# A change to a kernel

A Trainium2 kernel in Tile. Each change is traced through the code before it is run; then its result is given, and at the end why.

## The inputs

The reference program's inputs, by name, type and shape:

~~~text
L0_attn_x: float32 [16, 256, 128]
L0_attn_ln_g: float32 [128]
L0_attn_ln_b: float32 [128]
L0_attn_w_qkv: float32 [1024, 128]
L0_attn_w_out: float32 [128, 512]
L0_ffn_router_w: float32 [128, 8]
L0_ffn_router_b: float32 [8]
L0_ffn_sw1: float32 [128, 256]
L0_ffn_sb1: float32 [256]
L0_ffn_sw2: float32 [256, 128]
L0_ffn_sb2: float32 [128]
L0_ffn_rw1: float32 [8, 128, 256]
L0_ffn_rb1: float32 [8, 256]
L0_ffn_rw2: float32 [8, 256, 128]
L0_ffn_rb2: float32 [8, 128]
L1_attn_ln_w: float32 [128]
L1_attn_ln_b: float32 [128]
L1_attn_uv_w: float32 [640, 128]
L1_attn_uv_b: float32 [640]
L1_attn_gamma: float32 [2, 128]
L1_attn_beta: float32 [2, 128]
L1_attn_w: float32 [127]
L1_attn_o_w: float32 [128, 256]
L1_attn_o_b: float32 [128]
L1_ffn_gate_w: float32 [32, 128]
L1_ffn_gate_bias: float32 [32]
L1_ffn_expert_gate: float32 [32, 64, 128]
L1_ffn_expert_up: float32 [32, 64, 128]
L1_ffn_expert_down: float32 [32, 128, 64]
L1_ffn_shared_gate: float32 [128, 128]
L1_ffn_shared_up: float32 [128, 128]
L1_ffn_shared_down: float32 [128, 128]
~~~

## The kernel

This version passes the check below.

~~~python
import math
from contextlib import ExitStack
import numpy as np
import concourse.bass as bass
import concourse.tile as tile
from concourse import mybir
from concourse.masks import make_identity
from concourse._compat import with_exitstack
F32 = mybir.dt.float32
AF = mybir.ActivationFunctionType
ALU = mybir.AluOpType
AX = mybir.AxisListType
PSUM = bass.MemoryType.PSUM
P = 128
B, N, D = 16, 256, 128
T = B * N
G = 512
NG = T // G
NC = G // P
HEADS, DH = 8, 64
E0, H0 = 8, 256
E1, I1 = 32, 64
NGRP = 4
GE = E1 // NGRP
EPS = 1e-5
NEG = -3.4028234663852886e38
TAKEN = -(2.0 ** 127)
ROUTED = 2.5
VEC = {}
for _n, _k in (("ln_g", 1), ("ln_b", 1), ("sb1", 2), ("sb2", 1), ("rb1", 16), ("ln_w1", 1), ("ln_b1", 1),
               ("ub", 2), ("bb", 1), ("bsb", 1), ("g", 2), ("gs", 2), ("be", 2), ("bes", 2), ("ob", 1)):
    VEC[_n] = (sum(k for _, k in VEC.values()), _k)
NVEC = sum(k for _, k in VEC.values())
@with_exitstack
def two_layers(ctx: ExitStack, tc: tile.TileContext, a: dict, out: bass.AP):
    nc = tc.nc
    x_d = a["x"]
    const = ctx.enter_context(tc.tile_pool(name="const", bufs=1))
    keep = ctx.enter_context(tc.tile_pool(name="keep", bufs=NG + 1))
    small = ctx.enter_context(tc.tile_pool(name="small", bufs=4))
    ps = ctx.enter_context(tc.tile_pool(name="ps", bufs=6, space=PSUM))
    pacc = ctx.enter_context(tc.tile_pool(name="pacc", bufs=2, space=PSUM))
    def mm_tile(name):
        return ps.tile([P, G], F32, tag="mm", name=name)
    def acc_tile(name):
        return pacc.tile([P, G], F32, tag="acc", name=name)
    def load(name, shape, src=None, eng=None, pool=const):
        t = pool.tile(shape, F32, tag=name, name=name)
        (eng or nc.scalar).dma_start(out=t, in_=a[name] if src is None else src)
        return t
    xs = []
    for g in range(NG):
        xg = const.tile([P, NC, D], F32, tag=f"x{g}", name=f"x{g}")
        xs.append(xg)
    x_r = x_d.rearrange("(g c p) d -> g p c d", p=P, c=NC)
    nc.sync.dma_start(out=xs[0], in_=x_r[0])
    vec = load("vec", [P, NVEC])
    first = ExitStack()
    w_a = first.enter_context(tc.tile_pool(name="w_a", bufs=1))
    wv = load("wv", [P, 512], pool=w_a)
    wqk = load("wqk", [P, 512], pool=w_a)
    wqks = load("wqks", [P, 512], pool=w_a)
    cosq = load("cosq", [P, N], pool=w_a, eng=nc.sync)
    sinq = load("sinq", [P, N], pool=w_a, eng=nc.sync)
    cosk = load("cosk", [P, N], pool=w_a, eng=nc.sync)
    sink = load("sink", [P, N], pool=w_a, eng=nc.sync)
    mask = load("mask", [P, 2, N], pool=w_a, eng=nc.sync)
    wo = load("wo", [P, 4, D], pool=w_a)
    rtw = load("rtw", [P, E0])
    rtb = load("rtb", [P, NC, E0], src=a["rtb"].partition_broadcast(P))
    tie0 = load("tie0", [P, E0 * E0], src=a["tie0"].partition_broadcast(P))
    for g in range(1, NG):
        nc.sync.dma_start(out=xs[g], in_=x_r[g])
    sw1 = load("sw1", [P, H0])
    sw2 = load("sw2", [P, 2, D])
    rw1 = load("rw1", [P, E0, H0])
    rw2 = load("rw2", [P, 2 * E0, D])
    rb2 = load("rb2", [E0, D])
    sel0 = load("sel0", [E0, E0, P])
    gtw = load("gtw", [P, E1])
    gtb = load("gtb", [P, NC, E1], src=a["gtb"].partition_broadcast(P))
    tieg = load("tieg", [P, NGRP * NGRP], src=a["tieg"].partition_broadcast(P))
    def col(name, i=0):
        at = VEC[name][0] + i
        return vec[:, at : at + 1]
    ident = const.tile([P, P], F32, tag="ident", name="ident")
    make_identity(nc, ident)
    mhalf = const.tile([P, NC], F32, tag="mhalf", name="mhalf")
    nc.gpsimd.memset(mhalf, -0.5)
    w0_all = const.tile([P, NG, NC, E0], F32, tag="w0_all", name="w0_all")
    sc_all = const.tile([P, NG, NC, E1], F32, tag="sc_all", name="sc_all")
    def normalise(dst, src, name):
        st = small.tile([P, NC, 6], F32, tag="bst", name=f"bst_{name}")
        mv = small.tile([P, NC, 2], F32, tag="bmv", name=f"bmv_{name}")
        for c in range(NC):
            nc.vector.bn_stats(out=st[:, c, :], in_=src[:, c, :])
        for c in range(NC):
            nc.vector.bn_aggr(out=mv[:, c, :], in_=st[:, c, :])
        ve = small.tile([P, NC], F32, tag="bve", name=f"bve_{name}")
        nc.vector.tensor_scalar(ve, mv[:, :, 1], EPS, None, ALU.add)
        rs = small.tile([P, NC], F32, tag="brs", name=f"brs_{name}")
        nc.gpsimd.tensor_tensor(rs, ve, mhalf, ALU.pow)
        for c in range(NC):
            nc.vector.tensor_scalar(
                dst[:, c, :], src[:, c, :], mv[:, c, 0:1], rs[:, c : c + 1], ALU.subtract, ALU.mult
            )
    def transposed(src, name):
        t = mm_tile(name)
        for c in range(NC):
            nc.tensor.transpose(t[:, c * P : (c + 1) * P], src[:, c, :], ident)
        return t
    def weights_transposed(w, n, pool, name):
        t = mm_tile(f"{name}_ps")
        for c in range(NC):
            nc.tensor.transpose(t[:n, c * P : (c + 1) * P], w[:, c, :], ident)
        s = pool.tile([n, G], F32, tag=name, name=name)
        nc.vector.tensor_copy(s, t[:n, :])
        return s
    def before(rank, v, tie, n, name):
        v_o = v.unsqueeze(2).to_broadcast([P, NC, n, n])
        v_i = v.unsqueeze(3).to_broadcast([P, NC, n, n])
        gt = small.tile([P, NC, n, n], F32, tag=f"gt{n}", name=f"gt_{name}")
        eq = small.tile([P, NC, n, n], F32, tag=f"eq{n}", name=f"eq_{name}")
        nc.vector.tensor_tensor(gt, v_o, v_i, ALU.is_gt)
        nc.vector.tensor_tensor(eq, v_o, v_i, ALU.is_equal)
        nc.vector.tensor_tensor(
            eq.rearrange("p c i j -> p c (i j)"),
            eq.rearrange("p c i j -> p c (i j)"),
            tie.unsqueeze(1).to_broadcast([P, NC, n * n]),
            ALU.mult,
        )
        nc.vector.tensor_tensor(gt, gt, eq, ALU.add)
        nc.vector.tensor_reduce(rank, gt, AX.X, ALU.add)
    def route0(g, xnT):
        ps_r = mm_tile(f"rt_{g}")
        ps_r = ps_r[:, : NC * E0].rearrange("p (c e) -> p c e", e=E0)
        for c in range(NC):
            nc.tensor.matmul(ps_r[:, c, :], xnT[:, c * P : (c + 1) * P], rtw, start=True, stop=True)
        lg = small.tile([P, NC, E0], F32, tag="lg", name=f"lg_{g}")
        nc.vector.tensor_tensor(lg, ps_r, rtb, ALU.add)
        mx = small.tile([P, NC], F32, tag="rmx", name=f"rmx_{g}")
        nc.vector.tensor_reduce(mx, lg, AX.X, ALU.max)
        nc.vector.tensor_tensor(lg, lg, mx.unsqueeze(2).to_broadcast([P, NC, E0]), ALU.subtract)
        pr = small.tile([P, NC, E0], F32, tag="pr", name=f"pr_{g}")
        nc.scalar.activation(pr, lg, AF.Exp)
        sm = small.tile([P, NC], F32, tag="rsm", name=f"rsm_{g}")
        nc.vector.tensor_reduce(sm, pr, AX.X, ALU.add)
        nc.vector.reciprocal(sm, sm)
        nc.vector.tensor_tensor(pr, pr, sm.unsqueeze(2).to_broadcast([P, NC, E0]), ALU.mult)
        rk = small.tile([P, NC, E0], F32, tag="rk", name=f"rk_{g}")
        before(rk, pr, tie0, E0, f"r0_{g}")
        nc.vector.scalar_tensor_tensor(w0_all[:, g], rk, 2.0, pr, ALU.is_lt, ALU.mult)
    yTs, xnTs = [], []
    with first as pa:
        wk = pa.enter_context(tc.tile_pool(name="wkA", bufs=2))
        def prepare(g):
            xn = wk.tile([P, NC, D], F32, tag="xn", name=f"xn_{g}")
            normalise(xn, xs[g], f"a{g}")
            xh = wk.tile([P, NC, D], F32, tag="xh", name=f"xh_{g}")
            normalise(xh, xn, f"b{g}")
            t = transposed(xn, f"xnT_{g}")
            xnT = keep.tile([P, G], F32, tag="xnT", name=f"xnTs_{g}")
            nc.scalar.copy(xnT, t)
            t = transposed(xh, f"xhT_{g}")
            xhT = wk.tile([P, G], F32, tag="xhT", name=f"xhTs_{g}")
            nc.scalar.activation(xhT, t, AF.Identity, bias=col("ln_b"), scale=col("ln_g"))
            v = wk.tile([P, NC, 512], F32, tag="v", name=f"v_{g}")
            for c in range(NC):
                pv = mm_tile(f"pv_{g}_{c}")
                nc.tensor.matmul(pv, xhT[:, c * P : (c + 1) * P], wv, start=True, stop=True)
                nc.scalar.copy(v[:, c, :], pv)
            route0(g, xnT)
            xnTs.append(xnT)
            return xhT, v
        def over(t):
            return t.unsqueeze(1).to_broadcast([P, 2, N])
        def rotated(g, hp, xhT):
            h = slice(hp * P, (hp + 1) * P)
            pq = mm_tile(f"pq_{g}_{hp}")
            nc.tensor.matmul(pq, wqk[:, h], xhT, start=True, stop=True)
            pw = mm_tile(f"pw_{g}_{hp}")
            nc.tensor.matmul(pw, wqks[:, h], xhT, start=True, stop=True)
            got = []
            for what, cs, sn in (("q", cosq, sinq), ("k", cosk, sink)):
                r = wk.tile([P, 2, N], F32, tag=f"rot{what}", name=f"{what}_{g}_{hp}")
                s = wk.tile([P, 2, N], F32, tag=f"rots{what}", name=f"s{what}_{g}_{hp}")
                nc.vector.tensor_tensor(r, pq.rearrange("p (b n) -> p b n", n=N), over(cs), ALU.mult)
                nc.vector.tensor_tensor(s, pw.rearrange("p (b n) -> p b n", n=N), over(sn), ALU.mult)
                nc.gpsimd.tensor_tensor(r, r, s, ALU.add)
                got.append(r)
            return got
        def scores(q, k, b, name):
            pr = wk.tile([P, 2, 2, N], F32, tag="pr", name=f"p_{name}", bufs=3)
            mx = small.tile([P, 4], F32, tag="amx", name=f"mx_{name}")
            sm = small.tile([P, 4], F32, tag="asm", name=f"sm_{name}")
            for h in range(2):
                rows = slice(h * DH, (h + 1) * DH)
                sp = mm_tile(f"s_{name}_{h}").rearrange("p (i j) -> p i j", j=N)
                for i in range(2):
                    nc.tensor.matmul(
                        sp[:, i, :], q[rows, b, i * P : (i + 1) * P], k[rows, b, :], start=True, stop=True
                    )
                for i in range(2):
                    nc.vector.tensor_tensor_reduce(
                        out=pr[:, h, i, :], in0=sp[:, i, :], in1=mask[:, i, :], scale=1.0, scalar=NEG,
                        op0=ALU.add, op1=ALU.max, accum_out=mx[:, 2 * h + i : 2 * h + i + 1],
                    )
            nm = small.tile([P, 4], F32, tag="anm", name=f"nm_{name}")
            nc.vector.tensor_scalar(nm, mx, -1.0, None, ALU.mult)
            for n in range(4):
                row = pr[:, n // 2, n % 2, :]
                nc.scalar.activation(
                    row, row, AF.Exp, bias=nm[:, n : n + 1], scale=1.0, accum_out=sm[:, n : n + 1]
                )
            nc.vector.reciprocal(sm, sm)
            for n in range(4):
                row = pr[:, n // 2, n % 2, :]
                nc.vector.tensor_scalar(row, row, sm[:, n : n + 1], None, ALU.mult)
            return pr
        def attend(pr, v, oT, hp, b, name):
            pT = wk.tile([P, 2, 2, N], F32, tag="pT", name=f"pT_{name}")
            ot = acc_tile(f"o_{name}")
            for h in range(2):
                tp = mm_tile(f"t_{name}_{h}")
                for j in range(2):
                    for i in range(2):
                        at = j * N + i * P
                        nc.tensor.transpose(tp[:, at : at + P], pr[:, h, i, j * P : (j + 1) * P], ident)
                copy = nc.vector.tensor_copy if h else nc.scalar.copy
                copy(pT[:, h].rearrange("p j i -> p (j i)"), tp)
            for h in range(2):
                for j in range(2):
                    nc.tensor.matmul(
                        ot[h * DH : (h + 1) * DH, :N],
                        v[:, 2 * b + j, (2 * hp + h) * DH : (2 * hp + h + 1) * DH],
                        pT[:, h, j, :],
                        start=(j == 0),
                        stop=(j == 1),
                    )
            nc.scalar.copy(oT[:, hp, b * N : (b + 1) * N], ot[:, :N])
        def project(g, oT):
            yp = acc_tile(f"y0_{g}")
            for hp in range(4):
                nc.tensor.matmul(yp, wo[:, hp, :], oT[:, hp, :], start=(hp == 0), stop=(hp == 3))
            yT = keep.tile([P, G], F32, tag="yT", name=f"yT_{g}")
            nc.scalar.activation(yT, yp, AF.Identity, bias=col("sb2"))
            yTs.append(yT)
        pending = []
        ready = prepare(0)
        for g in range(NG):
            xhT, v = ready
            oT = wk.tile([P, 4, G], F32, tag="oT", name=f"oT_{g}")
            qk = rotated(g, 0, xhT)
            for hp in range(4):
                q, k = qk
                for b in range(2):
                    name = f"{g}_{hp}_{b}"
                    pr = scores(q, k, b, name)
                    if b == 0 and hp < 3:
                        qk = rotated(g, hp + 1, xhT)
                    if hp == 3 and b == 0 and g + 1 < NG:
                        ready = prepare(g + 1)
                    if pending:
                        pending.pop(0)()
                    def rest(pr=pr, v=v, oT=oT, hp=hp, b=b, name=name, g=g):
                        attend(pr, v, oT, hp, b, name)
                        if hp == 3 and b == 1:
                            project(g, oT)
                    pending.append(rest)
        for f in pending:
            f()
    late = ctx.enter_context(tc.tile_pool(name="late", bufs=1))
    uvu = load("uvu", [P, 256], pool=late, eng=nc.sync)
    uvv = load("uvv", [P, 256], pool=late, eng=nc.sync)
    uvb = load("uvb", [P, P], pool=late, eng=nc.sync)
    uvs = load("uvs", [P, P], pool=late, eng=nc.sync)
    vb = load("vb", [P, 256], src=a["vb"].partition_broadcast(P), pool=late, eng=nc.sync)
    cosr = load("cosr", [P, N], pool=late, eng=nc.sync)
    sinr = load("sinr", [P, N], pool=late, eng=nc.sync)
    biasT = load("biasT", [P, 2, N], pool=late, eng=nc.sync)
    ow = load("ow", [P, 2, D], pool=late, eng=nc.sync)
    sel1 = load("sel1", [E1, E1 // 2, P], pool=late, eng=nc.sync)
    eg = load("eg", [P, E1 // 2, P], pool=late, eng=nc.sync)
    eu = load("eu", [P, E1 // 2, P], pool=late, eng=nc.sync)
    ed = load("ed", [P, E1 // 2, D], pool=late, eng=nc.sync)
    sg = load("sg", [P, P], pool=late, eng=nc.sync)
    su = load("su", [P, P], pool=late, eng=nc.sync)
    sd = load("sd", [P, D], pool=late, eng=nc.sync)
    xhTs, xn1Ts = [], []
    with ExitStack() as pb:
        wk = pb.enter_context(tc.tile_pool(name="wkB", bufs=2))
        def finish0(g, yp):
            y = wk.tile([P, G], F32, tag="y", name=f"ys_{g}")
            nc.vector.tensor_tensor(y, yp, yTs[g], ALU.add)
            yr = y.rearrange("p (c t) -> p c t", t=P)
            t = transposed(yr, f"yt_{g}")
            nc.vector.tensor_tensor(xs[g], xs[g], t.rearrange("p (c d) -> p c d", d=D), ALU.add)
            xn = wk.tile([P, NC, D], F32, tag="xn", name=f"xn1_{g}")
            normalise(xn, xs[g], f"c{g}")
            nc.gpsimd.tensor_tensor(xs[g], xs[g], xn, ALU.add)
            xh = wk.tile([P, NC, D], F32, tag="xh", name=f"xh1_{g}")
            normalise(xh, xn, f"d{g}")
            t = transposed(xn, f"xn1T_{g}")
            xnT = keep.tile([P, G], F32, tag="xnT", name=f"xn1Ts_{g}")
            nc.scalar.copy(xnT, t)
            xn1Ts.append(xnT)
            t = transposed(xh, f"xh1T_{g}")
            xhT = keep.tile([P, G], F32, tag="yT", name=f"xh1Ts_{g}")
            nc.scalar.activation(xhT, t, AF.Identity, bias=col("ln_b1"), scale=col("ln_w1"))
            xhTs.append(xhT)
            gl = mm_tile(f"gl_{g}")
            for c in range(NC):
                nc.tensor.matmul(
                    gl[:, c * E1 : (c + 1) * E1], xnT[:, c * P : (c + 1) * P], gtw, start=True, stop=True
                )
            nc.vector.tensor_copy(sc_all[:, g].rearrange("p c e -> p (c e)"), gl[:, : NC * E1])
        last = None
        for g in range(NG):
            xnT = xnTs[g]
            wT = weights_transposed(w0_all[:, g], E0, wk, "wT0")
            yp = acc_tile(f"y1_{g}")
            nc.tensor.matmul(yp, rb2, wT, start=True, stop=False)
            queue = []
            for n in range(-1, E0):
                if n >= 0:
                    bc = mm_tile(f"bc0_{g}_{n}")
                    nc.tensor.matmul(bc, sel0[:, n, :], wT, start=True, stop=True)
                for c in range(2):
                    w1 = (sw1 if n < 0 else rw1[:, n])[:, c * P : (c + 1) * P]
                    b1 = col("sb1", c) if n < 0 else col("rb1", 2 * n + c)
                    w2 = sw2[:, c, :] if n < 0 else rw2[:, 2 * n + c, :]
                    hp = mm_tile(f"h0_{g}_{n}_{c}")
                    nc.tensor.matmul(hp, w1, xnT, start=True, stop=True)
                    h = wk.tile([P, G], F32, tag="h", name=f"h0s_{g}_{n}_{c}", bufs=4)
                    nc.scalar.activation(h, hp, AF.Gelu, bias=b1)
                    if n >= 0:
                        nc.vector.tensor_tensor(h, h, bc, ALU.mult)
                    queue.append((w2, h))
                    if len(queue) > 2:
                        w, r = queue.pop(0)
                        nc.tensor.matmul(yp, w, r, start=False, stop=False)
                if n == 0 and last is not None:
                    finish0(*last)
                    last = None
            for w, r in queue:
                nc.tensor.matmul(yp, w, r, start=False, stop=(r is queue[-1][1]))
            last = (g, yp)
        finish0(*last)
    with ExitStack() as pc:
        wk = pc.enter_context(tc.tile_pool(name="wkC", bufs=2))
        flat = sc_all.rearrange("p g c e -> p (g c e)")
        nc.scalar.activation(flat, flat, AF.Sigmoid)
        def route1(g):
            sc = sc_all[:, g]
            ch = small.tile([P, NC, E1], F32, tag="ch", name=f"ch_{g}")
            nc.vector.tensor_tensor(ch, sc, gtb, ALU.add)
            t8 = small.tile([P, NC * NGRP, 8], F32, tag="t8", name=f"t8_{g}")
            chg = ch.rearrange("p c (q e) -> p (c q) e", e=GE)
            for n in range(NC * NGRP):
                nc.vector.max(out=t8[:, n, :], in_=chg[:, n, :])
            gs = small.tile([P, NC, NGRP], F32, tag="gsum", name=f"gs_{g}")
            nc.vector.tensor_tensor(gs.rearrange("p c q -> p (c q)"), t8[:, :, 0], t8[:, :, 1], ALU.add)
            rk = small.tile([P, NC, NGRP], F32, tag="grk", name=f"grk_{g}")
            before(rk, gs, tieg, NGRP, f"r1_{g}")
            nc.vector.tensor_scalar(rk, rk, 2.0, None, ALU.is_lt)
            nc.vector.tensor_tensor(
                chg, chg, rk.rearrange("p c q -> p (c q)").unsqueeze(2).to_broadcast([P, NC * NGRP, GE]), ALU.mult
            )
            nc.vector.tensor_scalar(ch, ch, 0.0, None, ALU.add)
            m8 = small.tile([P, NC, 8], F32, tag="m8", name=f"m8_{g}")
            rp = small.tile([P, NC, E1], F32, tag="rp", name=f"rp_{g}")
            for c in range(NC):
                nc.vector.max(out=m8[:, c, :], in_=ch[:, c, :])
            for c in range(NC):
                nc.vector.match_replace(
                    out=rp[:, c, :], in_to_replace=m8[:, c, :], in_values=ch[:, c, :], imm_value=TAKEN
                )
            w = small.tile([P, NC, E1], F32, tag="w1", name=f"w1_{g}")
            nc.vector.scalar_tensor_tensor(w, rp, TAKEN, sc, ALU.is_equal, ALU.mult)
            sm = small.tile([P, NC], F32, tag="wsm", name=f"wsm_{g}")
            nc.vector.tensor_reduce(sm, w, AX.X, ALU.add)
            nc.vector.tensor_scalar(sm, sm, 1e-20, None, ALU.add)
            nc.vector.reciprocal(sm, sm)
            nc.vector.tensor_tensor(w, w, sm.unsqueeze(2).to_broadcast([P, NC, E1]), ALU.mult)
            nc.vector.tensor_scalar(w, w, ROUTED, None, ALU.mult)
            return weights_transposed(w, E1, wk, "wT1")
        def gau(g, zp):
            xhT = xhTs[g]
            u = wk.tile([P, 2, G], F32, tag="u", name=f"u_{g}", bufs=1)
            base = []
            for what, w, b in (("b", uvb, col("bb")), ("s", uvs, col("bsb"))):
                pb_ = mm_tile(f"pb{what}_{g}")
                nc.tensor.matmul(pb_, w, xhT, start=True, stop=True)
                t = wk.tile([P, G], F32, tag=f"base{what}", name=f"base{what}_{g}", bufs=1)
                nc.scalar.activation(t, pb_, AF.Silu, bias=b)
                base.append(t)
            v = wk.tile([P, NC, 256], F32, tag="v1", name=f"v1_{g}")
            for c2 in range(NC // 2):
                pv = mm_tile(f"pv1_{g}_{c2}").rearrange("p (c e) -> p c e", e=256)
                for c in range(2):
                    at = (2 * c2 + c) * P
                    nc.tensor.matmul(pv[:, c, :], xhT[:, at : at + P], uvv, start=True, stop=True)
                vv = v[:, 2 * c2 : 2 * c2 + 2, :]
                nc.vector.tensor_tensor(vv, pv, vb.unsqueeze(1).to_broadcast([P, 2, 256]), ALU.add)
                nc.scalar.activation(vv, vv, AF.Silu)
            for e in range(2):
                pu = mm_tile(f"pu_{g}_{e}")
                nc.tensor.matmul(pu, uvu[:, e * P : (e + 1) * P], xhT, start=True, stop=True)
                nc.scalar.activation(u[:, e, :], pu, AF.Silu, bias=col("ub", e))
            qk = []
            for n in range(2):
                r = wk.tile([P, 2, N], F32, tag=f"r1{n}", name=f"r1{n}_{g}")
                s = wk.tile([P, 2, N], F32, tag="r1s", name=f"r1s{n}_{g}")
                rf, sf = (t.rearrange("p b n -> p (b n)") for t in (r, s))
                nc.vector.tensor_scalar(rf, base[0], col("g", n), col("be", n), ALU.mult, ALU.add)
                nc.vector.tensor_scalar(sf, base[1], col("gs", n), col("bes", n), ALU.mult, ALU.add)
                nc.vector.tensor_tensor(r, r, cosr.unsqueeze(1).to_broadcast([P, 2, N]), ALU.mult)
                nc.gpsimd.tensor_tensor(s, s, sinr.unsqueeze(1).to_broadcast([P, 2, N]), ALU.mult)
                nc.gpsimd.tensor_tensor(r, r, s, ALU.add)
                qk.append(r)
            q, k = qk
            gated = wk.tile([P, 2, G], F32, tag="gated", name=f"gated_{g}")
            yield
            kerns = []
            for b in range(2):
                sp = mm_tile(f"s1_{g}_{b}")
                for j in range(2):
                    nc.tensor.matmul(
                        sp[:, j * N : (j + 1) * N], k[:, b, j * P : (j + 1) * P], q[:, b, :], start=True, stop=True
                    )
                kn = wk.tile([P, 2, N], F32, tag="kn", name=f"kn_{g}_{b}")
                kf = kn.rearrange("p j i -> p (j i)")
                nc.vector.scalar_tensor_tensor(
                    kf, sp, 1.0 / math.sqrt(128.0), biasT.rearrange("p j i -> p (j i)"), ALU.mult, ALU.add
                )
                nc.vector.scalar_tensor_tensor(kf, kf, 0.0, kf, ALU.max, ALU.mult)
                kerns.append(kn)
            yield
            for b in range(2):
                op = mm_tile(f"o1_{g}_{b}").rearrange("p (e i) -> p e i", i=N)
                for e in range(2):
                    for j in range(2):
                        nc.tensor.matmul(
                            op[:, e, :], v[:, 2 * b + j, e * P : (e + 1) * P], kerns[b][:, j, :],
                            start=(j == 0), stop=(j == 1),
                        )
                at = slice(b * N, (b + 1) * N)
                nc.vector.tensor_tensor(gated[:, :, at], op, u[:, :, at], ALU.mult)
            yield
            for e in range(2):
                nc.tensor.matmul(zp, ow[:, e, :], gated[:, e, :], start=False, stop=False)
            yield
        def finish1(g, zp):
            z = wk.tile([P, G], F32, tag="z", name=f"z_{g}", bufs=1)
            nc.scalar.activation(z, zp, AF.Identity, bias=col("ob"))
            t = transposed(z.rearrange("p (c t) -> p c t", t=P), f"zt_{g}")
            o = wk.tile([P, NC, D], F32, tag="o", name=f"out_{g}")
            nc.vector.tensor_tensor(o, xs[g], t.rearrange("p (c d) -> p c d", d=D), ALU.add)
            nc.sync.dma_start(out=out.rearrange("(g c p) d -> g p c d", p=P, c=NC)[g], in_=o)
        last = None
        wT = route1(0)
        for g in range(NG):
            xnT = xn1Ts[g]
            zp = acc_tile(f"z_{g}")
            queue = []
            attention = gau(g, zp)
            wT_next = None
            for n in range(-1, E1 // 2):
                wg, wu, wd = (sg, su, sd) if n < 0 else (eg[:, n, :], eu[:, n, :], ed[:, n, :])
                gp = mm_tile(f"g1_{g}_{n}")
                nc.tensor.matmul(gp, wg, xnT, start=True, stop=True)
                up = mm_tile(f"u1_{g}_{n}")
                nc.tensor.matmul(up, wu, xnT, start=True, stop=True)
                h = wk.tile([P, G], F32, tag="h1", name=f"h1_{g}_{n}", bufs=4)
                nc.scalar.activation(h, gp, AF.Silu)
                nc.vector.tensor_tensor(h, h, up, ALU.mult)
                if n >= 0:
                    bc = mm_tile(f"bc1_{g}_{n}")
                    nc.tensor.matmul(bc, sel1[:, n, :], wT, start=True, stop=True)
                    nc.vector.tensor_tensor(h, h, bc, ALU.mult)
                queue.append((wd, h))
                if len(queue) > 2:
                    w, r = queue.pop(0)
                    nc.tensor.matmul(zp, w, r, start=(n == 1), stop=False)
                if n == 0 and last is not None:
                    finish1(*last)
                if n in (2, 5, 8, 11):
                    next(attention)
                if n == 9 and g + 1 < NG:
                    wT_next = route1(g + 1)
            for w, r in queue:
                nc.tensor.matmul(zp, w, r, start=False, stop=(r is queue[-1][1]))
            wT = wT_next
            last = (g, zp)
        finish1(*last)
def _tables():
    f = np.float32
    c = {}
    inv = (f(1.0) / (10000.0 ** (np.arange(0, DH, 2) / DH)).astype(f)).astype(f)
    t = np.arange(3 * P, dtype=f)
    ang = (t[:, None] * inv[None, :]).astype(f).astype(np.float64)
    sbase = (np.arange(0, DH, 2) + 0.4 * DH) / (1.4 * DH)
    scale = sbase[None, :] ** ((t[:, None] - 192.0) / 64.0)
    def rows(m):
        return np.ascontiguousarray(np.tile(m.T, (4, 1)).astype(f))
    sign = np.repeat([-1.0, 1.0, -1.0, 1.0], 32)[:, None].astype(f)
    q, k = slice(P, 3 * P), slice(0, 2 * P)
    c["cosq"] = rows(np.cos(ang[q]) * scale[q] * DH ** -0.5)
    c["sinq"] = rows(np.sin(ang[q]) * scale[q] * DH ** -0.5) * sign
    c["cosk"] = rows(np.cos(ang[k]) / scale[k])
    c["sink"] = rows(np.sin(ang[k]) / scale[k]) * sign
    i, j = np.arange(N)[:, None], np.arange(N)[None, :]
    m = np.where(np.abs(i - j) > P, f(NEG), f(0)).astype(f)
    c["mask"] = m.reshape(2, P, N).transpose(1, 0, 2)
    inv = (10000.0 ** (np.arange(64) / 64)).astype(f)
    ang = (np.arange(N, dtype=f)[:, None] * inv[None, :]).astype(f).astype(np.float64)
    c["cosr"] = np.tile(np.cos(ang).T, (2, 1)).astype(f)
    c["sinr"] = np.concatenate([-np.sin(ang).T, np.sin(ang).T]).astype(f)
    s = np.zeros((E0, E0, P), f)
    s[np.arange(E0), np.arange(E0)] = 1
    c["sel0"] = s
    s = np.zeros((E1, E1 // 2, 2, I1), f)
    for e in range(E1):
        s[e, e // 2, e % 2] = 1
    c["sel1"] = s.reshape(E1, E1 // 2, P)
    for name, n in (("tie0", E0), ("tieg", NGRP)):
        c[name] = np.tril(np.ones((n, n), f), -1).reshape(-1)
    return {n: np.ascontiguousarray(v, dtype=f) for n, v in c.items()}
def _laid_out(v):
    d = {}
    d["x"] = v["L0_attn_x"].reshape(T, D)
    qk, vv = v["L0_attn_w_qkv"][:512], v["L0_attn_w_qkv"][512:]
    d["wqk"] = qk.T
    d["wqks"] = qk.reshape(HEADS, 2, 32, D)[:, ::-1].reshape(512, D).T
    d["wv"] = vv.T
    d["wo"] = v["L0_attn_w_out"].T.reshape(4, P, D).transpose(1, 0, 2)
    d["rtw"] = v["L0_ffn_router_w"]
    d["rtb"] = np.tile(v["L0_ffn_router_b"], (NC, 1))
    d["sw1"] = v["L0_ffn_sw1"]
    d["sw2"] = v["L0_ffn_sw2"].reshape(2, P, D).transpose(1, 0, 2)
    d["rw1"] = v["L0_ffn_rw1"].transpose(1, 0, 2)
    d["rw2"] = v["L0_ffn_rw2"].reshape(2 * E0, P, D).transpose(1, 0, 2)
    d["rb2"] = v["L0_ffn_rb2"]
    uw, ub = v["L1_attn_uv_w"], v["L1_attn_uv_b"]
    def swap(m):
        return np.concatenate([m[64:], m[:64]])
    d["uvu"], d["uvv"] = uw[:256].T, uw[256:512].T
    d["uvb"], d["uvs"] = uw[512:].T, swap(uw[512:]).T
    d["vb"] = ub[256:512]
    w = v["L1_attn_w"]
    diagonals = np.concatenate([np.repeat(w[:1], 65), w, w, np.repeat(w[126:], 192)])
    toeplitz = np.lib.stride_tricks.sliding_window_view(diagonals[::-1], N)[::-1]
    d["biasT"] = toeplitz.reshape(2, P, N).transpose(1, 0, 2)
    d["ow"] = v["L1_attn_o_w"].T.reshape(2, P, D).transpose(1, 0, 2)
    d["gtw"] = v["L1_ffn_gate_w"].T
    d["gtb"] = np.tile(v["L1_ffn_gate_bias"], (NC, 1))
    for n, src in (("eg", "expert_gate"), ("eu", "expert_up")):
        d[n] = v["L1_ffn_" + src].reshape(E1 // 2, P, D).transpose(2, 0, 1)
    d["ed"] = v["L1_ffn_expert_down"].reshape(E1 // 2, 2, D, I1).transpose(1, 3, 0, 2).reshape(P, E1 // 2, D)
    d["sg"], d["su"] = v["L1_ffn_shared_gate"].T, v["L1_ffn_shared_up"].T
    d["sd"] = v["L1_ffn_shared_down"].T
    ga, be = v["L1_attn_gamma"], v["L1_attn_beta"]
    cols = {
        "ln_g": v["L0_attn_ln_g"], "ln_b": v["L0_attn_ln_b"], "sb1": v["L0_ffn_sb1"].reshape(2, P),
        "sb2": v["L0_ffn_sb2"], "rb1": v["L0_ffn_rb1"].reshape(16, P), "ln_w1": v["L1_attn_ln_w"],
        "ln_b1": v["L1_attn_ln_b"], "ub": ub[:256].reshape(2, P), "bb": ub[512:], "bsb": swap(ub[512:]),
        "g": ga, "gs": np.stack([swap(r) for r in ga]), "be": be, "bes": np.stack([swap(r) for r in be]),
        "ob": v["L1_attn_o_b"],
    }
    d["vec"] = np.concatenate([cols[n].reshape(-1, P) for n in VEC]).T
    return {n: np.ascontiguousarray(m) for n, m in d.items()}
def kernel(**inputs):
    import concourse.bacc as _bacc
    from concourse.bass_utils import run_bass_kernel_spmd as _run
    arrays = {**_laid_out({n: np.asarray(m) for n, m in inputs.items()}), **_tables()}
    nc = _bacc.Bacc("TRN2", target_bir_lowering=False, num_devices=1)
    given, args = {}, {}
    for name, m in arrays.items():
        given[f"in_{name}_dram"] = m
        args[name] = nc.dram_tensor(f"in_{name}_dram", m.shape, mybir.dt.from_np(m.dtype), kind="ExternalInput").ap()
    got = nc.dram_tensor("out_0_dram", (T, D), F32, kind="ExternalOutput").ap()
    with tile.TileContext(nc) as tc:
        two_layers(tc, args, got)
    r = _run(nc, [given], core_ids=[0])
    return r.results[0]["out_0_dram"].reshape(B, N, D)
~~~

## The check

Each version is built for the chip and then run in the instruction-level simulator with its race detector on. The run must end, and the outputs must be finite and agree with the reference within bounds. A version can fail by a data race, a semaphore race, a deadlock, NaN or inf, wrong values, a read of memory that it has not written, or a refusal by the build. The simulator fills memory that was never written with NaN and refuses most reads of bytes that still belong to an earlier tile. Tile gives a tile its slot at its first write; tiles of one tag take their slots in the order in which the code first writes them, while other ready work may be reordered; a deadlock over slots is found when the kernel is built.

## Change 1, to the kernel above

~~~diff
--- before.py
+++ after.py
@@ -40,6 +40,7 @@
     small = ctx.enter_context(tc.tile_pool(name="small", bufs=4))
     ps = ctx.enter_context(tc.tile_pool(name="ps", bufs=6, space=PSUM))
     pacc = ctx.enter_context(tc.tile_pool(name="pacc", bufs=2, space=PSUM))
+    rows = ctx.enter_context(tc.tile_pool(name="rows", bufs=2, space=bass.MemoryType.DRAM))
     def mm_tile(name):
         return ps.tile([P, G], F32, tag="mm", name=name)
     def acc_tile(name):
@@ -76,7 +77,6 @@
     rw1 = load("rw1", [P, E0, H0])
     rw2 = load("rw2", [P, 2 * E0, D])
     rb2 = load("rb2", [E0, D])
-    sel0 = load("sel0", [E0, E0, P])
     gtw = load("gtw", [P, E1])
     gtb = load("gtb", [P, NC, E1], src=a["gtb"].partition_broadcast(P))
     tieg = load("tieg", [P, NGRP * NGRP], src=a["tieg"].partition_broadcast(P))
@@ -116,6 +116,10 @@
         s = pool.tile([n, G], F32, tag=name, name=name)
         nc.vector.tensor_copy(s, t[:n, :])
         return s
+    def stored(wT, n, name):
+        d = rows.tile([n, G], F32, tag=f"rows{n}", name=f"rows_{name}")
+        nc.sync.dma_start(out=d, in_=wT)
+        return d
     def before(rank, v, tie, n, name):
         v_o = v.unsqueeze(2).to_broadcast([P, NC, n, n])
         v_i = v.unsqueeze(3).to_broadcast([P, NC, n, n])
@@ -270,6 +274,7 @@
         for f in pending:
             f()
     late = ctx.enter_context(tc.tile_pool(name="late", bufs=1))
+    spread = ctx.enter_context(tc.tile_pool(name="spread", bufs=5))
     uvu = load("uvu", [P, 256], pool=late, eng=nc.sync)
     uvv = load("uvv", [P, 256], pool=late, eng=nc.sync)
     uvb = load("uvb", [P, P], pool=late, eng=nc.sync)
@@ -279,7 +284,6 @@
     sinr = load("sinr", [P, N], pool=late, eng=nc.sync)
     biasT = load("biasT", [P, 2, N], pool=late, eng=nc.sync)
     ow = load("ow", [P, 2, D], pool=late, eng=nc.sync)
-    sel1 = load("sel1", [E1, E1 // 2, P], pool=late, eng=nc.sync)
     eg = load("eg", [P, E1 // 2, P], pool=late, eng=nc.sync)
     eu = load("eu", [P, E1 // 2, P], pool=late, eng=nc.sync)
     ed = load("ed", [P, E1 // 2, D], pool=late, eng=nc.sync)
@@ -314,17 +318,25 @@
                     gl[:, c * E1 : (c + 1) * E1], xnT[:, c * P : (c + 1) * P], gtw, start=True, stop=True
                 )
             nc.vector.tensor_copy(sc_all[:, g].rearrange("p c e -> p (c e)"), gl[:, : NC * E1])
+        def weights0(g):
+            wT = weights_transposed(w0_all[:, g], E0, wk, "wT0")
+            d = stored(wT, E0, f"r0_{g}")
+            halves = []
+            for q in range(2):
+                bc = spread.tile([P, E0 // 2, G], F32, tag="bc", name=f"bc0_{g}_{q}")
+                e = slice(q * E0 // 2, (q + 1) * E0 // 2)
+                nc.sync.dma_start(out=bc, in_=d[e, :].partition_broadcast(P))
+                halves.append(bc)
+            return wT, halves
         last = None
+        weights = weights0(0)
         for g in range(NG):
             xnT = xnTs[g]
-            wT = weights_transposed(w0_all[:, g], E0, wk, "wT0")
+            wT, halves = weights
             yp = acc_tile(f"y1_{g}")
             nc.tensor.matmul(yp, rb2, wT, start=True, stop=False)
             queue = []
             for n in range(-1, E0):
-                if n >= 0:
-                    bc = mm_tile(f"bc0_{g}_{n}")
-                    nc.tensor.matmul(bc, sel0[:, n, :], wT, start=True, stop=True)
                 for c in range(2):
                     w1 = (sw1 if n < 0 else rw1[:, n])[:, c * P : (c + 1) * P]
                     b1 = col("sb1", c) if n < 0 else col("rb1", 2 * n + c)
@@ -334,6 +346,7 @@
                     h = wk.tile([P, G], F32, tag="h", name=f"h0s_{g}_{n}_{c}", bufs=4)
                     nc.scalar.activation(h, hp, AF.Gelu, bias=b1)
                     if n >= 0:
+                        bc = halves[n // 4][:, n % 4, :]
                         nc.vector.tensor_tensor(h, h, bc, ALU.mult)
                     queue.append((w2, h))
                     if len(queue) > 2:
@@ -342,6 +355,8 @@
                 if n == 0 and last is not None:
                     finish0(*last)
                     last = None
+                if n == 2 and g + 1 < NG:
+                    weights = weights0(g + 1)
             for w, r in queue:
                 nc.tensor.matmul(yp, w, r, start=False, stop=(r is queue[-1][1]))
             last = (g, yp)
@@ -383,7 +398,18 @@
             nc.vector.reciprocal(sm, sm)
             nc.vector.tensor_tensor(w, w, sm.unsqueeze(2).to_broadcast([P, NC, E1]), ALU.mult)
             nc.vector.tensor_scalar(w, w, ROUTED, None, ALU.mult)
-            return weights_transposed(w, E1, wk, "wT1")
+            d = stored(weights_transposed(w, E1, wk, "wT1"), E1, f"r1_{g}")
+            quarters = []
+            pairs = d.rearrange("(n two) t -> two n t", two=2)
+            for q in range(4):
+                bc = spread.tile([P, 4, G], F32, tag="bc", name=f"bc1_{g}_{q}")
+                for h in range(2):
+                    nc.sync.dma_start(
+                        out=bc[h * I1 : (h + 1) * I1],
+                        in_=pairs[h, 4 * q : 4 * q + 4, :].partition_broadcast(I1),
+                    )
+                quarters.append(bc)
+            return quarters
         def gau(g, zp):
             xhT = xhTs[g]
             u = wk.tile([P, 2, G], F32, tag="u", name=f"u_{g}", bufs=1)
@@ -475,9 +501,7 @@
                 nc.scalar.activation(h, gp, AF.Silu)
                 nc.vector.tensor_tensor(h, h, up, ALU.mult)
                 if n >= 0:
-                    bc = mm_tile(f"bc1_{g}_{n}")
-                    nc.tensor.matmul(bc, sel1[:, n, :], wT, start=True, stop=True)
-                    nc.vector.tensor_tensor(h, h, bc, ALU.mult)
+                    nc.vector.tensor_tensor(h, h, wT[n // 4][:, n % 4, :], ALU.mult)
                 queue.append((wd, h))
                 if len(queue) > 2:
                     w, r = queue.pop(0)
@@ -516,13 +540,6 @@
     ang = (np.arange(N, dtype=f)[:, None] * inv[None, :]).astype(f).astype(np.float64)
     c["cosr"] = np.tile(np.cos(ang).T, (2, 1)).astype(f)
     c["sinr"] = np.concatenate([-np.sin(ang).T, np.sin(ang).T]).astype(f)
-    s = np.zeros((E0, E0, P), f)
-    s[np.arange(E0), np.arange(E0)] = 1
-    c["sel0"] = s
-    s = np.zeros((E1, E1 // 2, 2, I1), f)
-    for e in range(E1):
-        s[e, e // 2, e % 2] = 1
-    c["sel1"] = s.reshape(E1, E1 // 2, P)
     for name, n in (("tie0", E0), ("tieg", NGRP)):
         c[name] = np.tril(np.ones((n, n), f), -1).reshape(-1)
     return {n: np.ascontiguousarray(v, dtype=f) for n, v in c.items()}
~~~

### Trace

1. The diff, in order.
- A `rows` pool is opened in DRAM, bufs=2, with tags `rows8` [8,512] and `rows32` [32,512].
- `sel0` leaves `const`, and its matmuls into the `mm` PSUM tag go.
- `stored` writes a transposed weight tile to DRAM from the sync queue.
- `spread` is opened beside `late`: SBUF, bufs=5, tag `bc`, tiles [128,4,512] F32.
- `sel1` leaves `late`.
- `weights0` transposes, stores and reads back two halves, called before the loop and at `n == 2`.
- The layer 0 multiply reads `halves[n // 4][:, n % 4, :]`.
- `route1` now returns four `quarters`, each filled by two DMAs of 64 partitions.
- The layer 1 multiply reads `wT[n // 4][:, n % 4, :]`.
- The two selector tables leave `_tables`.

2. Values in layer 0. `wT` is [8,512], with expert e on row e. Half q takes rows 4q to 4q+3, so n=0 reads half 0 row 0, n=5 reads half 1 row 1, and n=7 reads half 1 row 3. Every partition receives the same row, which is what the `sel0` matmul produced. For n=-1 nothing is read.

3. Values in layer 1. `d.rearrange("(n two) t -> two n t", two=2)` puts expert 2n+h at `pairs[h, n]`. Quarter q holds n=4q to 4q+3, with h=0 on partitions 0–63 and h=1 on 64–127. Old `sel1` had `s[e, e // 2, e % 2] = 1` over 64 columns each, the same map. For n=15, quarter 3 index 3 gives experts 30 and 31. Both halves of the tile are written before the read.

4. Does the read back from DRAM race its store? A queue does not order a DMA that reads what an earlier DMA on it wrote; the Trainium skill's DMA page requires a wait on the first one's completion. Here `d` is a pool tile, and both `out=d` and `in_=d[e, :]` (or `pairs[h, ...]`) are accesses to it, so Tile records the read after write and emits that semaphore.

5. Can the `bc` slots form a cycle? In layer 0, two halves of g are live and two more are asked for at n=2: four of five slots. For g=1 the fifth slot comes first, then the slots of g=0, whose reads all precede in code. In layer 1, `route1(g + 1)` at n=9 wants four slots. Quarters 0 and 1 of g have had their last reads at n=3 and n=7, and one slot is spare, so three writes can start. The fourth waits for quarter 2, last read at n=11. That read depends on `gp`, `up` and the vector multiply, none of which needs the waiting DMA; the sync queue's only other work in the loop is the output store. No cycle is visible. `wT0` and `wT1` have two slots and are released after their matmul or store.

6. Is there room in SBUF? `spread` is five slots of 4·512·4 = 8192 bytes: 40960 bytes per partition, open through phases B and C. Removed: `sel0` 8·128·4 = 4096 and `sel1` 16·128·4 = 8192. Net growth is 28672 bytes, so the total has to be formed for phase C.
- `const`: xs 8·2048 = 16384; rw1 and rw2 16384; sw1, sw2, w0_all 3072; sc_all 4096; rb2, gtb, ident 1536; tie0 256; vec 144; rtw, rtb, gtw, tieg, mhalf 368. Sum 42240.
- `keep`: 9 slots × 2 tags × 2048 = 36864.
- `small`: one set of tags. Normalisation 160; gt8 and eq8 2048; gt4 and eq4 512; lg, pr, rk, rmx, rsm 416; amx, asm, anm 48; ch, t8, rp, w1 2048; gsum, grk, m8, wsm 272. That is 5504, times 4 = 22016.
- `late` after the removal: uvu, uvv, vb, cosr, sinr, ow 6144; uvb, uvs 1024; biasT 2048; eg, eu, ed 24576; sg, su, sd 1536. Sum 35328.
- `spread`: 40960.
Together these are 177408 bytes before any phase pool.

7. Phase B adds `wkB`: y, xn, xh, wT0 at 4096 each and h at 8192, so 24576. The total is 201984, about 197 KiB. The Trainium skill's SBUF page gives 224 KiB per partition, of which about 208 KiB (212992 bytes) is usable after the descriptor scratch. Phase B fits.

8. Phase C adds `wkC`: u 4096; baseb and bases 4096; v1 8192; r10 and r11 8192; r1s 4096; gated 8192; kn 4096; z 2048; o 4096; h1 8192; wT1 4096. Sum 59392. The total is 177408 + 59392 = 236800 bytes, about 231 KiB. This exceeds 212992 by 23808 bytes, and exceeds even the physical 229376.

9. Does the same count agree with the passing version? It gives 236800 − 40960 + 12288 = 208128 bytes, about 203 KiB, under 208 KiB. The count is consistent with a kernel that fitted with under 5 KiB spare, and 28 KiB of growth cannot fit there. Can any counted pool be closed by then? `first` and `wkB` are left out as closed. `const`, `keep` and `small` are entered on `ctx`, as are `late` and `spread`, and live to the end. Padding only adds.

10. Operand rules: the vector multiplies now read SBUF instead of PSUM, all starting at partition 0. The DMAs touch DRAM and SBUF only, with the partition in dim 0 on the SBUF side. These raise nothing.

11. Weighing: the values, ordering and slots hold up, but the layer 1 work pool cannot be placed beside `spread`. That is met at build, on every schedule. The forecast is a refusal for lack of SBUF space.

Verdict before the run: the build refuses it (chance of passing: 4 in 100).

### Result

The version was refused by the build.

~~~text
ValueError: Not enough space for pool "wkC" with 58 kb per partition, max_allocated=0 in MemoryType.SB. There was 34.0625 kb per partition left
  Pool allocated at kernel.py:365
  line 600, in kernel: two_layers(tc, args, got)
~~~

## Trying a fix

Step 8 found it. `wkC` asks 58 KiB, exactly its 59392 bytes, and 34.0625 KiB is left: 24512 bytes short. A repair must free that much; removing three 8192-byte slots of `spread` frees 24576 in one line and keeps the DMA broadcasts.

~~~diff
--- before.py
+++ after.py
@@ -275,5 +275,5 @@
             f()
     late = ctx.enter_context(tc.tile_pool(name="late", bufs=1))
-    spread = ctx.enter_context(tc.tile_pool(name="spread", bufs=5))
+    spread = ctx.enter_context(tc.tile_pool(name="spread", bufs=2))
     uvu = load("uvu", [P, 256], pool=late, eng=nc.sync)
     uvv = load("uvv", [P, 256], pool=late, eng=nc.sync)
~~~

The space left becomes 34880 + 24576 = 59456 bytes against 59392, a margin of 64. Two slots hold both halves in layer 0. In layer 1 quarter 2 waits for the reads of quarter 0 up to n=3, and quarter 3 for those up to n=7; those reads need no later quarter, so no slot cycle is visible. The remaining risk is the scheduling of waiting DMAs. Chance of passing: 82 in 100.

The patched version passed the check.

The run confirms that two `bc` slots fit and that neither layer deadlocks, in the simulator and not on a chip. The patch cures the fault. It gives up prefetch depth: in layer 1 the next group's first quarter waits for reads up to n=11 and its second for reads up to n=15. Putting `rw1` and `rw2` in a pool that closes before `wkC` opens would free 16384 bytes, by the count alone enough with `bufs=4`; no run tested that, nor whether the freed bytes would lie where `wkC` can use them.

## Why change 1 failed

A pool reserves its `bufs`, or a tag's own where it is given, times the largest tile of each tag for as long as it is open, and all pools open together must fit in what the Trainium skill's SBUF page leaves usable. `spread` is entered on `ctx`, so it stays beside `wkC`. Before the change the broadcasts went through PSUM slots, and beyond the `wT0` and `wT1` tiles, which stay, the selector tables were all they cost in SBUF.

On a chip. The build refuses this version, so no program exists and nothing reaches a chip.

The trace in hindsight. Step 8 decided it, and steps 6 and 9 hold with it. Its overrun of 23808 is 704 below the 24512 that the build reports, likely mostly because step 6 counts unpadded tiles; step 9 allowed that padding only adds.

Step 5 is false in "the sync queue's only other work in the loop is the output store": `stored` also issues on `nc.sync`, inside `route1(g + 1)`, ahead of the `bc` loads. The conclusion does not rest on it.

The failing version was never run, but the patched version keeps its value maps and its read back through DRAM, and passed with them. Step 5's slot order for five slots was not tested; the run bears on two.

To carry over. When a change opens or enlarges a pool, multiply its `bufs`, or a tag's own where it is given, by the largest tile of each tag and add up every pool open in the fullest phase, here `wkC`, against the usable bytes per partition.
